# Recurrent stage: the gated state input is transposed into one fixed buffer that feeds the step, and GpSimd files a copy for the output phase

A Trainium2 kernel in raw Bass, reviewed for correctness before it was run.

## The reference

~~~python
import numpy as np
import jax
import jax.numpy as jnp
def _softmax(x, axis=-1):
    return jax.nn.softmax(x, axis=axis)
def _gelu(x):
    return jax.nn.gelu(x, approximate=True)
def _silu(x):
    return jax.nn.silu(x)
def _sigmoid(x):
    return jax.nn.sigmoid(x)
def _layernorm(x, axis=-1, eps=1e-05):
    m = jnp.mean(x, axis=axis, keepdims=True)
    v = jnp.var(x, axis=axis, keepdims=True)
    return (x - m) / jnp.sqrt(v + eps)
def _scatter_add(tgt, idx, src, axis=0):
    return tgt.at[idx].add(src)
def _segment_sum(src, seg, n):
    return jax.ops.segment_sum(src, seg, n)
kernel_name = 'mk_adaln_ffn_d2_seqx_r2_535917'
def setup_inputs(seed: int=0):
    np.random.seed(seed)
    _w = jnp.asarray
    def _rec_inputs():
        import jax
        import jax.numpy as jnp
        _rk = jax.random.key(seed)
        x = -0.0002928 + 1 * jax.random.normal(jax.random.fold_in(_rk, 1), (32, 128, 512), jnp.float32)
        _lenS = 128 - jax.random.randint(jax.random.fold_in(_rk, 7), (32,), 0, max(1, 128 // 4) + 1, jnp.int32)
        _lenS2 = 128 - jax.random.randint(jax.random.fold_in(_rk, 8), (32,), 0, max(1, 128 // 4) + 1, jnp.int32)
        cond_1024 = 0.000887014 + 1.03683 * jax.random.normal(jax.random.fold_in(_rk, 11), (32, 512), jnp.float32)
        itok_BxS_2_50255 = jax.random.randint(jax.random.fold_in(_rk, 12), (32, 128), 2, 25128, jnp.int32)
        return (x, cond_1024, itok_BxS_2_50255)
    x, cond_1024, itok_BxS_2_50255 = _rec_inputs()
    def _L0_cond_setup():
        import jax, jax.numpy as jnp
        import numpy as np
        TOP_K = 2
        N_EXPERTS = 8
        N_SHARED = 1
        EPS = 1e-09
        key = jax.random.key(seed)
        ks = jax.random.split(key, 10)
        B, T, d = (2, 1024, 512)
        h_s, h_r, E = (1024, 256, N_EXPERTS)
        return {'x': jax.random.normal(ks[0], (B, T, d), jnp.float32), 't_emb': jax.random.normal(ks[1], (B, d), jnp.float32), 'router_w': jax.random.normal(ks[2], (E, d), jnp.float32) * 0.01, 'router_t_w': jax.random.normal(ks[3], (E, d), jnp.float32) * 0.01, 'router_bias': jnp.zeros((E,), jnp.float32), 'sw1': jax.random.normal(ks[4], (h_s, d), jnp.float32) * 0.02, 'sw3': jax.random.normal(ks[5], (h_s, d), jnp.float32) * 0.02, 'sw2': jax.random.normal(ks[6], (d, h_s), jnp.float32) * 0.02, 'rw1': jax.random.normal(ks[7], (E, h_r, d), jnp.float32) * 0.02, 'rw2': jax.random.normal(ks[8], (E, d, h_r), jnp.float32) * 0.02}
    _L0_cond_all = _L0_cond_setup()
    _L0_cond_in = {k: v for k, v in _L0_cond_all.items() if k in ('router_w', 'router_t_w', 'router_bias', 'sw1', 'sw3', 'sw2', 'rw1', 'rw2')}
    del _L0_cond_all
    def _L0_ffn_setup():
        import jax, jax.numpy as jnp
        import numpy as np
        B, S, H = (8, 2048, 512)
        NAV = 128
        E = 8
        F = 2 * H
        key = jax.random.key(seed)
        ks = jax.random.split(key, 12)
        def w(k, shape, fan_in):
            return jax.random.normal(k, shape, dtype=jnp.float32) / np.sqrt(fan_in)
        return {'hidden_states': jax.random.normal(ks[0], (B, S, H), dtype=jnp.float32), 'Wp1': w(ks[1], (H, NAV), H), 'bp1': jnp.zeros((NAV,), jnp.float32), 'Wp2': w(ks[2], (NAV, E), NAV), 'bp2': jnp.zeros((E,), jnp.float32), 'W1': w(ks[3], (E, H, F), H), 'b1': jnp.zeros((E, F), jnp.float32), 'W2': w(ks[4], (E, F, H), F), 'b2': jnp.zeros((E, H), jnp.float32), 'Wo': w(ks[5], (H, H), H), 'bo': jnp.zeros((H,), jnp.float32)}
    _L0_ffn_all = _L0_ffn_setup()
    _L0_ffn_in = {k: v for k, v in _L0_ffn_all.items() if k in ('Wp1', 'bp1', 'Wp2', 'bp2', 'W1', 'b1', 'W2', 'b2', 'Wo', 'bo')}
    del _L0_ffn_all
    def _L1_cond_setup():
        import jax, jax.numpy as jnp
        import numpy as np
        HASH_PRIME = 5099
        MIN_CAPACITY = 4
        key = jax.random.key(seed)
        ks = jax.random.split(key, 8)
        B, T, D, F, E = (8, 1024, 512, 1024, 16)
        return {'x': jax.random.normal(ks[0], (B, T, D), dtype=jnp.float32), 'token_ids': jax.random.randint(ks[1], (B, T), 0, 50257, dtype=jnp.int32), 'shift_state': jax.random.normal(ks[2], (B, D), dtype=jnp.float32), 'time_maa_k': jax.random.uniform(ks[3], (D,), dtype=jnp.float32), 'time_maa_r': jax.random.uniform(ks[4], (D,), dtype=jnp.float32), 'w_recept': jax.random.normal(ks[5], (D, D), dtype=jnp.float32) * 0.02, 'w_key': jax.random.normal(ks[6], (E, D, F), dtype=jnp.float32) * 0.02, 'w_value': jax.random.normal(ks[7], (E, F, D), dtype=jnp.float32) * 0.02}
    _L1_cond_all = _L1_cond_setup()
    _L1_cond_in = {k: v for k, v in _L1_cond_all.items() if k in ('time_maa_k', 'time_maa_r', 'w_recept', 'w_key', 'w_value')}
    del _L1_cond_all
    def _L1_ffn_setup():
        import jax, jax.numpy as jnp
        import numpy as np
        from jax import lax
        T, B, I, M, O = (128, 64, 512, 512, 512)
        def _xavier(key, shape):
            fan_out, fan_in = shape
            limit = float(np.sqrt(6.0 / (fan_in + fan_out)))
            return jax.random.uniform(key, shape, jnp.float32, -limit, limit)
        key = jax.random.key(seed)
        ks = jax.random.split(key, 9)
        x = jax.random.normal(ks[0], (T, B, I), jnp.float32)
        return {'x': x, 'wf': _xavier(ks[1], (M, I)), 'uf': _xavier(ks[2], (M, M)), 'bf': jnp.zeros((M,), jnp.float32), 'wi': _xavier(ks[3], (M, I)), 'ui': _xavier(ks[4], (M, M)), 'bi': jnp.zeros((M,), jnp.float32), 'wc': _xavier(ks[5], (M, I)), 'uc': _xavier(ks[6], (M, M)), 'bc': jnp.zeros((M,), jnp.float32), 'wo': _xavier(ks[7], (O, I)), 'uo': _xavier(ks[8], (O, M)), 'bo': jnp.zeros((O,), jnp.float32), 'in_c': jnp.zeros((M,), jnp.float32)}
    _L1_ffn_all = _L1_ffn_setup()
    _L1_ffn_in = {k: v for k, v in _L1_ffn_all.items() if k in ('wf', 'uf', 'bf', 'wi', 'ui', 'bi', 'wc', 'uc', 'bc', 'wo', 'uo', 'bo', 'in_c')}
    del _L1_ffn_all
    return {'x': x, 'cond_1024': cond_1024, 'itok_BxS_2_50255': itok_BxS_2_50255, 'L0_cond_router_w': _L0_cond_in['router_w'], 'L0_cond_router_t_w': _L0_cond_in['router_t_w'], 'L0_cond_router_bias': _L0_cond_in['router_bias'], 'L0_cond_sw1': _L0_cond_in['sw1'], 'L0_cond_sw3': _L0_cond_in['sw3'], 'L0_cond_sw2': _L0_cond_in['sw2'], 'L0_cond_rw1': _L0_cond_in['rw1'], 'L0_cond_rw2': _L0_cond_in['rw2'], 'L0_ffn_Wp1': _L0_ffn_in['Wp1'], 'L0_ffn_bp1': _L0_ffn_in['bp1'], 'L0_ffn_Wp2': _L0_ffn_in['Wp2'], 'L0_ffn_bp2': _L0_ffn_in['bp2'], 'L0_ffn_W1': _L0_ffn_in['W1'], 'L0_ffn_b1': _L0_ffn_in['b1'], 'L0_ffn_W2': _L0_ffn_in['W2'], 'L0_ffn_b2': _L0_ffn_in['b2'], 'L0_ffn_Wo': _L0_ffn_in['Wo'], 'L0_ffn_bo': _L0_ffn_in['bo'], 'L1_cond_time_maa_k': _L1_cond_in['time_maa_k'], 'L1_cond_time_maa_r': _L1_cond_in['time_maa_r'], 'L1_cond_w_recept': _L1_cond_in['w_recept'], 'L1_cond_w_key': _L1_cond_in['w_key'], 'L1_cond_w_value': _L1_cond_in['w_value'], 'L1_ffn_wf': _L1_ffn_in['wf'], 'L1_ffn_uf': _L1_ffn_in['uf'], 'L1_ffn_bf': _L1_ffn_in['bf'], 'L1_ffn_wi': _L1_ffn_in['wi'], 'L1_ffn_ui': _L1_ffn_in['ui'], 'L1_ffn_bi': _L1_ffn_in['bi'], 'L1_ffn_wc': _L1_ffn_in['wc'], 'L1_ffn_uc': _L1_ffn_in['uc'], 'L1_ffn_bc': _L1_ffn_in['bc'], 'L1_ffn_wo': _L1_ffn_in['wo'], 'L1_ffn_uo': _L1_ffn_in['uo'], 'L1_ffn_bo': _L1_ffn_in['bo'], 'L1_ffn_in_c': _L1_ffn_in['in_c']}
def reference(x, cond_1024, itok_BxS_2_50255, L0_cond_router_w, L0_cond_router_t_w, L0_cond_router_bias, L0_cond_sw1, L0_cond_sw3, L0_cond_sw2, L0_cond_rw1, L0_cond_rw2, L0_ffn_Wp1, L0_ffn_bp1, L0_ffn_Wp2, L0_ffn_bp2, L0_ffn_W1, L0_ffn_b1, L0_ffn_W2, L0_ffn_b2, L0_ffn_Wo, L0_ffn_bo, L1_cond_time_maa_k, L1_cond_time_maa_r, L1_cond_w_recept, L1_cond_w_key, L1_cond_w_value, L1_ffn_wf, L1_ffn_uf, L1_ffn_bf, L1_ffn_wi, L1_ffn_ui, L1_ffn_bi, L1_ffn_wc, L1_ffn_uc, L1_ffn_bc, L1_ffn_wo, L1_ffn_uo, L1_ffn_bo, L1_ffn_in_c):
    import jax
    import jax.numpy as jnp
    def _L0_cond_ref(x, t_emb, router_w, router_t_w, router_bias, sw1, sw3, sw2, rw1, rw2):
        import jax, jax.numpy as jnp
        import numpy as np
        TOP_K = 2
        N_EXPERTS = 8
        N_SHARED = 1
        EPS = 1e-09
        B, T, C = x.shape
        N = B * T
        x_flat = x.reshape(N, C)
        shared_out = jnp.einsum('nh,dh->nd', jax.nn.silu(x_flat @ sw1.T) * (x_flat @ sw3.T), sw2)
        t_bias = t_emb @ router_t_w.T
        t_bias_flat = jnp.broadcast_to(t_bias[:, None, :], (B, T, N_EXPERTS)).reshape(N, N_EXPERTS)
        s = jax.nn.sigmoid((x_flat @ router_w.T + t_bias_flat).astype(jnp.float32))
        sel_scores = s + router_bias
        _, topk_idx = jax.lax.top_k(sel_scores, TOP_K)
        s_sel = jnp.take_along_axis(s, topk_idx, axis=1)
        denom = jnp.sum(s_sel, axis=1, keepdims=True)
        gates = jnp.where(denom > EPS, s_sel / (denom + EPS), 1.0 / TOP_K).astype(x.dtype)
        combine = jnp.sum(gates[:, :, None] * jax.nn.one_hot(topk_idx, N_EXPERTS, dtype=x.dtype), axis=1)
        H = jax.nn.gelu(jnp.einsum('nd,ehd->enh', x_flat, rw1), approximate=False)
        O = jnp.einsum('enh,edh->end', H, rw2)
        routed_out = jnp.einsum('end,ne->nd', O, combine)
        out = (shared_out + routed_out) / (N_SHARED + TOP_K)
        return out.reshape(B, T, C)
    def _L0_ffn_ref(hidden_states, Wp1, bp1, Wp2, bp2, W1, b1, W2, b2, Wo, bo):
        import jax, jax.numpy as jnp
        import numpy as np
        B, S, H = (8, 2048, 512)
        NAV = 128
        E = 8
        F = 2 * H
        last = hidden_states[:, -1, :]
        logits = jax.nn.gelu(last @ Wp1 + bp1, approximate=False) @ Wp2 + bp2
        action_probs = jax.nn.softmax(logits, axis=-1)
        sel = jnp.argmax(action_probs, axis=-1)
        w1 = W1[sel]
        w2 = W2[sel]
        h = jax.nn.gelu(jnp.einsum('bsh,bhf->bsf', hidden_states, w1) + b1[sel][:, None, :], approximate=False)
        reasoned = jnp.einsum('bsf,bfh->bsh', h, w2) + b2[sel][:, None, :]
        out = reasoned @ Wo + bo
        return hidden_states + 0.3 * out
    def _L1_cond_ref(x, token_ids, shift_state, time_maa_k, time_maa_r, w_recept, w_key, w_value):
        import jax, jax.numpy as jnp
        import numpy as np
        HASH_PRIME = 5099
        MIN_CAPACITY = 4
        B, T, D = x.shape
        E = w_key.shape[0]
        N = B * T
        C = max(MIN_CAPACITY, N // E)
        xprev = jnp.concatenate([shift_state[:, None, :], x[:, :-1]], axis=1)
        dxprev = xprev - x
        xk = x + dxprev * time_maa_k
        xr = x + dxprev * time_maa_r
        e_idx = token_ids.reshape(N).astype(jnp.int32) * HASH_PRIME % E
        onehot = (e_idx[:, None] == jnp.arange(E, dtype=jnp.int32)[None, :]).astype(jnp.int32)
        pos = jnp.take_along_axis(jnp.cumsum(onehot, axis=0), e_idx[:, None], axis=1)[:, 0] - 1
        keep = pos < C
        slot = jnp.where(keep, e_idx * C + pos, E * C)
        xk_flat = xk.reshape(N, D)
        buf = jnp.zeros((E * C + 1, D), dtype=x.dtype).at[slot].set(xk_flat)
        expert_in = buf[:E * C].reshape(E, C, D)
        h = jnp.square(jax.nn.relu(jnp.einsum('ecd,edf->ecf', expert_in, w_key)))
        expert_out = jnp.einsum('ecf,efd->ecd', h, w_value)
        out_pad = jnp.concatenate([expert_out.reshape(E * C, D), jnp.zeros((1, D), dtype=x.dtype)], axis=0)
        y = out_pad[slot].reshape(B, T, D)
        r = jax.nn.sigmoid(jnp.einsum('btd,ed->bte', xr, w_recept))
        return r * y
    def _L1_ffn_ref(x, wf, uf, bf, wi, ui, bi, wc, uc, bc, wo, uo, bo, in_c):
        import jax, jax.numpy as jnp
        import numpy as np
        from jax import lax
        T, B, I, M, O = (128, 64, 512, 512, 512)
        def _xavier(key, shape):
            fan_out, fan_in = shape
            limit = float(np.sqrt(6.0 / (fan_in + fan_out)))
            return jax.random.uniform(key, shape, jnp.float32, -limit, limit)
        batch = x.shape[1]
        c0 = jnp.broadcast_to(in_c, (batch, in_c.shape[0]))
        def step(c, xt):
            ft = jax.nn.sigmoid(xt @ wf.T + c @ uf.T + bf)
            it = jax.nn.sigmoid(xt @ wi.T + c @ ui.T + bi)
            gt = jnp.tanh(xt @ wc.T + c @ uc.T + bc)
            c = ft * c + it * gt
            return (c, None)
        c_final, _ = lax.scan(step, c0, x)
        h = jnp.tanh(jnp.einsum('tbi,oi->tbo', x, wo) + c_final @ uo.T + bo)
        return h
    x = x + _L0_ffn_ref(_L0_cond_ref(x, cond_1024, L0_cond_router_w, L0_cond_router_t_w, L0_cond_router_bias, L0_cond_sw1, L0_cond_sw3, L0_cond_sw2, L0_cond_rw1, L0_cond_rw2), L0_ffn_Wp1, L0_ffn_bp1, L0_ffn_Wp2, L0_ffn_bp2, L0_ffn_W1, L0_ffn_b1, L0_ffn_W2, L0_ffn_b2, L0_ffn_Wo, L0_ffn_bo)
    x = x + _L1_ffn_ref(_L1_cond_ref(x, itok_BxS_2_50255, cond_1024, L1_cond_time_maa_k, L1_cond_time_maa_r, L1_cond_w_recept, L1_cond_w_key, L1_cond_w_value), L1_ffn_wf, L1_ffn_uf, L1_ffn_bf, L1_ffn_wi, L1_ffn_ui, L1_ffn_bi, L1_ffn_wc, L1_ffn_uc, L1_ffn_bc, L1_ffn_wo, L1_ffn_uo, L1_ffn_bo, L1_ffn_in_c)
    return x
_drawn_inputs = setup_inputs
def setup_inputs(seed=0):
    import zlib
    import numpy as np
    out = dict(_drawn_inputs(seed))
    spreads = {'L0_cond_router_bias': (0.0, 0.434),
     'L0_ffn_bp1': (0.0, 0.1),
     'L0_ffn_bp2': (0.0, 0.1),
     'L0_ffn_b1': (0.0, 0.568),
     'L0_ffn_b2': (0.0, 0.268),
     'L0_ffn_bo': (0.0, 0.27),
     'L1_ffn_bf': (0.0, 0.1),
     'L1_ffn_bi': (0.0, 0.302),
     'L1_ffn_bc': (0.0, 0.1),
     'L1_ffn_bo': (0.0, 0.1),
     'L1_ffn_in_c': (0.0, 0.305)}
    factors = {'cond_1024': 3.667,
     'L0_cond_router_w': 5.308,
     'L0_cond_router_t_w': 3.873,
     'L0_ffn_Wp1': 3.877,
     'L0_ffn_W1': 8.0,
     'L0_ffn_W2': 3.856,
     'L1_cond_time_maa_r': 8.0,
     'L1_cond_w_recept': 4.668,
     'L1_ffn_wf': 8.0,
     'L1_ffn_wi': 8.0}
    for name, (base, spread) in spreads.items():
        noise = np.random.default_rng([zlib.crc32(name.encode()), seed]).standard_normal(out[name].shape)
        drawn = base * np.exp(spread * noise) if base else spread * noise
        out[name] = jnp.asarray(drawn.astype(out[name].dtype))
    for name, factor in factors.items():
        out[name] = (out[name] * factor).astype(out[name].dtype)
    return out
~~~

## The kernel before

This version passed the check below.

Parts that the change does not touch are left out, as marked.

~~~python
import concourse.bass as bass
from concourse import mybir
from contextlib import ExitStack
FP32 = mybir.dt.float32
FP32R = mybir.dt.float32r
BF16 = mybir.dt.bfloat16
I32 = mybir.dt.int32
U32 = mybir.dt.uint32
ALU = mybir.AluOpType
ACT = mybir.ActivationFunctionType
AX = mybir.AxisListType.X
P = 128
NB = 32
NTOK = NB * P
D = 512
DC = D // P
HS = 1024
HC = HS // P
HR = 256
RC = HR // P
ER = 8
EH = 16
CAP = NTOK // EH
RT = 2 * NTOK // P + ER
NSLOT = RT * P
SLOT1, SLOT2, SLOTH, GATE1, GATE2, TOKEN = range(6)
REC = 6
EARLY = 5
ROUTED_BYTES = ER * 4 * HS * 4
AHEAD_BYTES = 4 * D * 4
UNITS = 6
STATE_BYTES = (2 * D + 2 * UNITS * HS + 2 * D + D) * 4
EPS = 1e-9
DVE_BIG = 3.0e38
NW = 3
CHECKED = (40, 48, 56, 64, RT)
CHOICE_BYTES = DC * D * 4
FIRST_BYTES = (D + 16) * 4
HALF_BYTES = NW * DC * 2 * HS * 4
# ... lines 40 to 80 left out
def load_places(eng, dst, places, sem):
    for g in range(P // 32):
        eng.dma_start(dst[32 * g:32 * g + 32, 0:4], places[:, g].rearrange("(s t) -> t s", t=32),
                      allow_slow_non_contiguous=True).then_inc(sem, 16)
def turn_quarters(dve, dst, src):
    return dve.transpose(dst.rearrange("p k (s t) -> p k s t", t=32), src.rearrange("p (s k a) -> p k s a", s=4, a=32))
def sems(nc, ctx, prefix, names):
    own = {n[1:]: nc.alloc_semaphore(prefix + n[1:]) for n in names.split() if n[0] == "~"}
    names = " ".join(n for n in names.split() if n[0] != "~")
    made = {n: ctx.enter_context(nc.semaphore(prefix + n)) for n in names.split()}
# ... lines 91 to 100 left out
def stage_shared(nc, ins, d, keep):
    G = 8
    TG = NB // G
    NU = 12
    d["w"] = nc.dram_tensor("mid_w", [2 * ER + 2, P, DC, 2, HS], FP32, kind="Internal").ap()
    raw_experts = ins["rw"].rearrange("e p (l n) -> p e l n", l=2)
    keep["table"] = nc.alloc_sbuf_tensor("table", [1, 4, NB], I32, side="right")
    keep["rec"] = nc.alloc_sbuf_tensor("first_rec", [P, REC], I32, side="right")
    keep["unused_by"] = nc.alloc_sbuf_tensor("unused_by", [1, 2, len(CHECKED)], I32, side="right")
# ... lines 110 to 121 left out
    with ExitStack() as ctx:
        right = lambda n, s, t=FP32: ctx.enter_context(nc.sbuf_tensor("s1_" + n, s, t, side="right"))
        sb = lambda n, s, t=FP32: ctx.enter_context(nc.sbuf_tensor("s1_" + n, s, t))
        ps = lambda n, s, t=FP32: ctx.enter_context(nc.psum_tensor("s1_" + n, s, t))
        S = sems(nc, ctx, "s1_", "const ~hash_const ~late_const ~x_in0 ~x_in1 logits_t logits_sum logits bias_ps bias "
# ... lines 127 to 178 left out
        NPAIR = 2 * TG
# ... lines 180 to 196 left out
        COLUMNS = ((0, 0), (0, 1), (1, 0), (1, 1))
# ... lines 198 to 213 left out
        PARTS = [(w, k) for w in ("w1", "w2") for k in range(DC)]
        NPART = len(PARTS)
        POINTS = HC + TG
# ... lines 217 to 292 left out
        def _(act):
            for k in range(DC):
                act.dma_start(columns[0][0][:, k], ins["sw"][k, :, 0:D]).then_inc(S[f"first_w{k}"], 16)
            for dst, src, name in ((rt_w[:], ins["rt_w"], "const"), (cond_t[:], ins["cond_t"], "const"),
                                   (r_w[:], ins["r_w"], "const"), (tri_f[:], ins["c_tri"], "const"),
                                   (ident[:], ins["c_ident"], "const")):
                act.dma_start(dst, src).then_inc(S[name], 16)
            def x_hi(g):
                act.wait_ge(S["xt_in"], g * 16)
                wait_for(act, S["gu"], g * HC)
# ... lines 303 to 373 left out
            for g in range(G):
                chunks(g)
                if g + 1 < G:
                    x_hi(g + 1)
                o_out(g)
        @block.vector
        def _(dve):
# ... lines 381 to 395 left out
            hid = hash_id[:]
            def x_lo(g):
                dve.wait_ge(S["xt_hi"], g + DC)
                dve.tensor_tensor(xt_lo[:], x_raw, xt_hi[:], ALU.subtract).then_inc(S["xt_lo"], 1)
# ... lines 400 to 606 left out
            slots()
            x_lo(1)
            for point in range(HC, POINTS):
                if is_part(0, point):
                    part_lo(part_at(0, point))
            places()
            for g in range(1, G):
# ... lines 614 to 634 left out
                if g + 1 < G:
                    x_lo(g + 1)
                for point in range(HC, POINTS):
                    if is_part(g, point):
# ... lines 639 to 773 left out
def stage_routed(nc, ins, d, keep):
    with ExitStack() as ctx:
        sb = lambda n, s, t=FP32: ctx.enter_context(nc.sbuf_tensor("s2_" + n, s, t))
        ps = lambda n, s, t=FP32: ctx.enter_context(nc.psum_tensor("s2_" + n, s, t))
        S = sems(nc, ctx, "s2_", "w_in5 w_in6 w_in7 w_hi w_lo wo_in0 wo_in1 wo_hi wo_lo tx x_hi x_lo mm1 "
                 "gelu th h_hi h_lo mm2 o_ready ~o_out0 ~o_out1 ~o_out2 ~o_out3 "
                 "~s4_rec_in0 ~s4_shared_in ~s4_x_in ~s4_params_in ~s4_first_w10 ~s4_first_w11 ~s4_first_w20 ~s4_first_w21 "
                 "y_ready rec_in shared_in params_in ~rows_in dve turned turned_read nav nav_gelu logits shifted prob_e "
                 "key key_turned key_read logits_read ordered")
        E = keep["early"]
# ... lines 784 to 789 left out
        ctx.enter_context(nc.sbuf_tensor("s2_loaded_ahead", [P, (ROUTED_BYTES + AHEAD_BYTES) // 4], FP32, side="right"))
        right = lambda n, s, t=FP32: ctx.enter_context(nc.sbuf_tensor("s2_" + n, s, t, side="right"))
        NI = 4
        x_hi = sb("x_hi", [P, 2, DC, P], FP32R)
        x_lo = sb("x_lo", [P, 2, DC, P], FP32R)
        h = sb("h", [P, 2, HR])
        ht_hi = sb("ht_hi", [P, 2, RC, P], FP32R)
# ... lines 797 to 800 left out
        WO_AT = (5, 10)
        CHOICE = 2
# ... lines 803 to 805 left out
        LATE = [(e, layer) for e in range(EARLY, ER) for layer in range(2)]
        LATE_AT = 2
# ... lines 808 to 840 left out
        def _(sp):
# ... lines 842 to 846 left out
            for dst, src in ((wp1[:], ins["wp1"]), (wp2[:], ins["wp2"]), (bp1[:], ins["bp1"]),
                             (bp2[:], ins["bp2"].partition_broadcast(NB)), (number[:], ins["c_eight"]),
                             (batch_no[:], ins["c_batch"])):
                sp.dma_start(dst, src).then_inc(S["params_in"], 16)
            def store(i):
                sp.wait_ge(S["o_ready"], i + 1)
                sp.dma_start(d["routed"][i * P:(i + 1) * P], o_sb[:, i % NI]).then_inc(S[f"o_out{i % NI}"], 16)
            def load(i):
                if i == WO_AT[0] + DC - 1:
                    sp.wait_ge(S["wo_lo"], DC)
                    sp.dma_start(wo_raw[:], ins["square"][1]).then_inc(S["wo_in1"], 16)
                if i == WO_AT[1] + DC - 1:
                    sp.wait_ge(S["wo_lo"], 2 * DC)
                    sp.wait_ge(E["rec_out"], 16)
                    sp.dma_start(rec[:], d["rec"][:, P - 1, :]).then_inc(S["rec_in"], 16)
                    sp.dma_start(shared, d["shared"][:, P - 1, :]).then_inc(S["shared_in"], 16)
                if i == CHECKED[0] - 4:
# ... lines 864 to 891 left out
        def _(pool):
            for i in range(NI, RT):
# ... lines 894 to 897 left out
                if i == ER + 2 * NI + 2 + CHOICE:
                    pool.wait_ge(S["rec_in"], 16)
                    pool.wait_ge(S["wo_lo"], 2 * DC)
                    for n in range(NI):
                        pool.wait_ge(S[f"o_out{n}"], 16 * ER // NI)
# ... lines 903 to 907 left out
        def _(act):
            def x_hi_(i):
                act.wait_ge(S["tx"], i + 1)
                wait_for(act, S["mm1"], i - 1)
                act.activation(x_hi[:, i % 2], tx_ps[i % 2][:], ACT.Copy).then_inc(S["x_hi"], 1)
            def gelu(i):
                act.wait_ge(S["mm1"], i + 1)
# ... lines 915 to 924 left out
            def late_hi(i):
                n = i - LATE_AT
                if 0 <= n < len(LATE):
                    e, layer = LATE[n]
                    act.wait_ge(S[f"w_in{e}"], 16)
                    act.activation(w[:, e, layer, 0], w_raw[e][:, layer, 1], ACT.Copy).then_inc(S["w_hi"], 1)
            def wo_hi(i):
                if i in wo_piece:
                    m, k = wo_piece[i]
                    if k == 0:
                        act.wait_ge(S[f"wo_in{m}"], 16)
                    act.activation(keep["wo_hi"][:, m, k], quarter(wo_raw)[:, k], ACT.Copy).then_inc(S["wo_hi"], 1)
            def choose(i):
                i -= CHOICE
# ... lines 939 to 944 left out
                if i == 25:
                    act.wait_ge(S["shifted"], 1)
                    act.activation(v[:, 1], v[:, 0], ACT.Exp, accum_out=c[:, 1:2]).then_inc(S["prob_e"], 1)
            straight(RT, [(1, x_hi_), (2, gelu), (3, o_copy), (2, h_hi), (0, late_hi), (3, wo_hi), (0, choose)])
        @block.vector
        def _(dve):
# ... lines 951 to 958 left out
            def x_lo_(i):
                dve.wait_ge(S["x_hi"], i + 1)
                dve.tensor_tensor(x_lo[:, i % 2], tx_ps[i % 2][:], x_hi[:, i % 2], ALU.subtract).then_inc(S["x_lo"], 1)
            def h_lo(i):
                dve.wait_ge(S["h_hi"], i + 1)
                dve.tensor_tensor(ht_lo[:, i % 2], th_ps[i % 2], ht_hi[:, i % 2], ALU.subtract).then_inc(S["h_lo"], 1)
            def late_lo(i):
                n = i - LATE_AT
                if 0 <= n < len(LATE):
                    e, layer = LATE[n]
                    dve.wait_ge(S["w_hi"], n + 1)
                    dve.tensor_tensor(w[:, e, layer, 1], w_raw[e][:, layer, 1], w[:, e, layer, 0],
                                      ALU.subtract).then_inc(S["w_lo"], 1)
            def wo_lo(i):
                if i in wo_piece:
                    m, k = wo_piece[i]
                    dve.wait_ge(S["wo_hi"], DC * m + k + 1)
                    dve.tensor_tensor(keep["wo_lo"][:, m, k], quarter(wo_raw)[:, k], keep["wo_hi"][:, m, k],
                                      ALU.subtract).then_inc(S["wo_lo"], 1)
            new, rank, halves = turn_f[:, 0], turn_f[:, 1], turn_f[:, 2:4]
            run_no, later, is_last = run_f[:, 0], run_f[:, 1], run_f[:, 2]
            def combine():
                dve.wait_ge(S["params_in"], 16 * 6)
                dve.wait_ge(S["shared_in"], 16)
                dve.wait_ge(S["rows_in"], 32)
# ... lines 984 to 1035 left out
            def choose(i):
# ... lines 1037 to 1058 left out
                if i == 33:
                    next_runs()
            straight(RT, [(1, x_lo_), (2, h_lo), (0, late_lo), (3, wo_lo), (0, choose)])
        @block.tensor
        def _(pe):
            now = {}
            CHOSEN = {20: "turned_read", 22: "nav_gelu", 24: "logits_read", 28: "key_read"}
# ... lines 1066 to 1069 left out
            def turn_x(i):
                pe.wait_ge(E[f"tile_in{i % NI}"], i // NI * 16 + 16)
                wait_for(pe, S["x_lo"], i - 1)
                for k in range(DC):
                    mm = pe.transpose(tx_ps[i % 2][:, k], x[:, i % NI, k * P:(k + 1) * P], ident[:])
                mm.then_inc(S["tx"], 1)
            def up(i):
                pe.wait_ge(S["x_lo"], i + 1)
                if EARLY <= i < ER:
                    pe.wait_ge(S["w_lo"], 2 * (i - EARLY) + 1)
                wait_for(pe, S["gelu"], i - 1)
                for k in range(DC):
                    c = slice(k * HR, (k + 1) * HR)
                    mm = product(pe, h_ps[i % 2][:], (x_hi[:, i % 2, k], x_lo[:, i % 2, k]),
                                 (weights(i, 0, 0, c), weights(i, 0, 1, c)), k == 0, k == DC - 1)
                mm.then_inc(S["mm1"], 1)
# ... lines 1086 to 1130 left out
def stage_ffn(nc, ins, d, keep):
    with ExitStack() as ctx:
        sb = lambda n, s, t=FP32: ctx.enter_context(nc.sbuf_tensor("s4_" + n, s, t))
        ps = lambda n, s, t=FP32: ctx.enter_context(nc.psum_tensor("s4_" + n, s, t))
        S = sems(nc, ctx, "s4_", "rec_in1 hrec_in0 hrec_in1 ~routed1_in ~routed2_in b1_in b2_in "
# ... lines 1136 to 1139 left out
        R = keep["routed"]
        S = S | {n: R["s4_" + n] for n in ("rec_in0", "shared_in", "x_in", "params_in", "first_w10", "first_w11", "first_w20", "first_w21")}
# ... lines 1142 to 1147 left out
        right = lambda n, s, t=FP32: ctx.enter_context(nc.sbuf_tensor("s4_" + n, s, t, side="right"))
# ... lines 1149 to 1178 left out
        shift = sb("shift", [P, P])
        wo_hi, wo_lo = keep["wo_hi"], keep["wo_lo"]
        x1 = sb("x1", [P, D])
        xr = sb("xr", [P, D])
# ... lines 1183 to 1205 left out
        def _(sp):
            def load_rec(i, n, turn):
# ... lines 1208 to 1210 left out
                wait_for(sp, S["y"], i - 1)
                sp.dma_start(rec[:, n], d["rec"][b]).then_inc(S[f"rec_in{n}"], 16)
            def load_shared(i, n, turn):
                if isinstance(i, int) and i == 0:
# ... lines 1215 to 1265 left out
        def _(pool):
            def gather(i, n, turn):
                if isinstance(i, int) and i == 0:
                    for m in range(4):
                        pool.wait_ge(R[f"o_out{m}"], 16 * RT // 4)
                pool.wait_ge(S[f"rec_in{n}"], turn * 16 + 16)
                for k, slot in enumerate((SLOT1, SLOT2)):
                    wait_apart(pool, S[("part_y", "y")[k]], i)
# ... lines 1274 to 1394 left out
        def _(dve):
# ... lines 1396 to 1426 left out
            def combine(i, n, turn):
                dve.wait_ge(S[f"rec_in{n}"], turn * 16 + 16)
                dve.wait_ge(S["shared_in"], i * 16 + 16)
                dve.wait_ge(S["routed1_in"], i * 16 + 16)
# ... lines 1431 to 1488 left out
        def _(pe):
# ... lines 1490 to 1554 left out
            def square(out, m, parts, name):
                for k in range(DC):
                    mm = product(pe, out, (parts[0][:, k], parts[1][:, k]), (wo_hi[:, m, k], wo_lo[:, m, k]),
                                 k == 0, k == DC - 1)
                mm.then_inc(S[name], 1)
# ... lines 1560 to 1590 left out
def stage_hashed(nc, ins, d, keep):
    with ExitStack() as ctx:
        sb = lambda n, s, t=FP32: ctx.enter_context(nc.sbuf_tensor("s5_" + n, s, t))
        ps = lambda n, s, t=FP32: ctx.enter_context(nc.psum_tensor("s5_" + n, s, t))
        S = sems(nc, ctx, "s5_", "w1_in w2_in w1_hi w1_lo w2_hi w2_lo tx0 tx1 x_hi0 x_hi1 x_lo0 x_lo1 "
                 "g_in g_hi g_lo h_ps pos relu h_hi h_lo mm2 o_ready0 o_ready1 ~o_out0 ~o_out1 "
                 "rec_in r_in c_in c_turned c_hi u_in u_hi u_lo u_again_in")
        keep["hashed"] = S
        ident = keep["ident"]
        F = keep["ffn"]
        S = S | {f"x_in{m}": F[f"first_hash{m}"] for m in range(2)}
        at = nc.sbuf_top
        ahead = lambda n, s, past, t=FP32: nc.alloc_sbuf_tensor_at("s6_" + n, s, t, offset=at - past * 4)
        keep["c"] = ahead("c", [P, D], D)
        keep["r"] = ahead("r", [P, D], 2 * D)
# ... lines 1606 to 1609 left out
        right = lambda n, s, t=FP32: ctx.enter_context(nc.sbuf_tensor("s5_" + n, s, t, side="right"))
        GP = 3 * DC * D // EH
# ... lines 1612 to 1616 left out
        w1_lo, w1_hi, w1_raw = keep["w1_lo"], keep["w1_hi"], keep["w1_raw"]
        x_hi = right("x_hi", [P, DC, CAP], FP32R)
        o_1 = right("o_1", [P, D])
        w2_raw = right("w2_raw", [P, DC, HS])
        w2_hi = right("w2_hi", [P, DC, HS], FP32R)
        x_lo = right("x_lo", [P, DC, CAP], FP32R)
        o_0 = right("o_0", [P, D])
        o_sb = [o_0, o_1]
        NST = 4
        staged = right("staged", [P, NST, HS])
        w2_lo = sb("w2_lo", [P, DC, HS], FP32R)
        NQ = 4
# ... lines 1629 to 1641 left out
        def _(sp):
# ... lines 1643 to 1661 left out
            def load_ahead(e):
                if isinstance(e, int) and e == EH - 1:
                    sp.wait_ge(F["r_out"], 16 * NB)
                    sp.dma_start(staged[:], ins["gate_w"][0:NST].rearrange("u p n -> p u n")).then_inc(S["u_in"], 16)
                    sp.wait_ge(keep["early"]["quarter_out"], 16)
                    load_places(sp, first_rec, d["hash_quarter"][0], S["rec_in"])
                    for m in range(2):
                        sp.wait_ge(S[f"tx{m}"], EH)
                    sp.dma_start(first_c[:], ins["in_c"].partition_broadcast(P)).then_inc(S["c_in"], 16)
                    load_by_quarters(sp, first_r, d["r"][0], S["r_in"])
            def load_last_units(e):
                if isinstance(e, int) and e == EH - 1:
# ... lines 1674 to 1682 left out
            sp.wait_ge(S["o_out0"], 16 * EH)
            sp.wait_ge(S["rec_in"], 64)
            sp.wait_ge(S["r_in"], 64)
        @block.scalar
        def _(act):
# ... lines 1688 to 1700 left out
            def x_hi_(m):
                def stage(e):
                    act.wait_ge(S[f"tx{m}"], e + 1)
                    wait_for(act, S["h_ps"], NQ * e)
                    act.activation(x_hi[:, :, rows(m)], tx_ps[m][:], ACT.Copy).then_inc(S[f"x_hi{m}"], 1)
                return stage
            def relu(q):
# ... lines 1708 to 1750 left out
        def _(dve):
# ... lines 1752 to 1775 left out
            def x_lo_(m):
                def stage(e):
                    dve.wait_ge(S[f"x_hi{m}"], e + 1)
                    dve.tensor_tensor(x_lo[:, :, rows(m)], tx_ps[m][:], x_hi[:, :, rows(m)],
                                      ALU.subtract).then_inc(S[f"x_lo{m}"], 1)
                return stage
            def unit_lo(first, end):
# ... lines 1783 to 1790 left out
                if isinstance(e, int) and e == EH - 1:
                    dve.wait_ge(S["c_hi"], 1)
                    dve.tensor_tensor(keep["c_lo"][:], tx_ps[0][:], keep["c_hi"][:], ALU.subtract)
            w1 = lambda c0, c1: split_w("w1", w1_raw, w1_hi, w1_lo, c0, c1)
            w2 = lambda c0, c1: split_w("w2", w2_raw, w2_hi, w2_lo, c0, c1)
            software_pipeline(dve, EH, [
                (2, g_lo), (1, w2(0, 2)), (1, relu2(0)), (1, w2(2, 3)), (1, relu2(1)), (1, h_lo(0)), (1, w2(3, 4)),
                (1, unit_lo(0, 1)), (1, relu2(2)), (1, h_lo(1)), (1, unit_lo(1, 2)), (1, relu2(3)), (1, h_lo(2)),
                (1, h_lo(3)), (1, unit_lo(2, 4)), (1, state_lo), (1, unit_lo(4, UNITS)), (0, x_lo_(0)), (0, x_lo_(1)),
                (0, w1(0, 4))])
        @block.tensor
        def _(pe):
            def turn_x(m):
                def stage(e):
                    pe.wait_ge(S[f"x_in{m}"], e * 16 + 16)
                    wait_for(pe, S[f"x_lo{m}"], e)
                    for k in range(DC):
                        mm = pe.transpose(tx_ps[m][:, k], x[:, m, k * P:(k + 1) * P], ident[:])
                    mm.then_inc(S[f"tx{m}"], 1)
                return stage
            def up(q):
                def stage(e):
                    if q == 0:
                        for m in range(2):
                            pe.wait_ge(S[f"x_lo{m}"], e + 1)
                        wait_for(pe, S["w1_lo"], (e + 1 - done["w1"]) * DC)
                    wait_for(pe, S["relu"], NQ * (e - 1) + q + 1)
                    for c in range(2):
                        chunk = slice((2 * q + c) * P, (2 * q + c + 1) * P)
                        for k in range(DC):
                            mm = product(pe, h_ps[q][:, c], (w1_hi[:, k, chunk], w1_lo[:, k, chunk]),
                                         (x_hi[:, k], x_lo[:, k]), k == 0, k == DC - 1)
                    mm.then_inc(S["h_ps"], 1)
                return stage
            def down(m):
                def stage(e):
                    wait_for(pe, S[f"o_ready{m}"], e)
                    for k in range(HC):
                        if k % 2 == 0:
                            pe.wait_ge(S["w2_lo"], e * DC + k // 2 + 1)
                            pe.wait_ge(S["h_lo"], NQ * e + k // 2 + 1)
                        mm = product(pe, o_ps[m][:], (ht_hi[:, k, rows(m)], ht_lo[:, k, rows(m)]),
                                     (w2_chunk(w2_hi, k), w2_chunk(w2_lo, k)), k == 0, k == HC - 1)
                    mm.then_inc(S["mm2"], 1)
                return stage
            def turn_state(e):
                if isinstance(e, int) and e == EH - 1:
                    pe.wait_ge(S["c_in"], 16)
                    pe.wait_ge(S["x_lo0"], EH)
                    for k in range(DC):
                        mm = pe.transpose(tx_ps[0][:, k], first_c[:, k * P:(k + 1) * P], ident[:])
                    mm.then_inc(S["c_turned"], 1)
            software_pipeline(pe, EH, [
                (1, up(0)), (1, up(1)), (1, up(2)), (1, up(3)), (1, turn_state), (0, turn_x(0)), (0, turn_x(1)), (1, down(0)),
                (1, down(1))])
def stage_recurrent(nc, ins, d, keep, out):
    with ExitStack() as ctx:
        sb = lambda n, s, t=FP32: ctx.enter_context(nc.sbuf_tensor("s6_" + n, s, t))
        ps = lambda n, s, t=FP32: ctx.enter_context(nc.psum_tensor("s6_" + n, s, t))
        S = sems(nc, ctx, "s6_", "params_in wo_in wo_hi wo_lo rec_in ~y_in r_in r_sig x2 x2t x_hi x_lo xpart "
                 "gates added acted ig fc c tc c_hi c_lo late_in uo_in ct_ready const_ps const "
                 "p_hi p_lo p_ps p_add p_tanh x1_in0 x1_in1 x1_in2 x1_in3 p_out out0 out1 out2 out3")
        H = keep["hashed"]
        ctx.enter_context(nc.sbuf_tensor("s6_loaded_ahead", [P, STATE_BYTES // 4], FP32, side="right"))
        NG = 3
        G_G, G_I, G_F = range(NG)
        ident = keep["ident"]
        wx_hi, wx_lo = keep["wx_hi"], keep["wx_lo"]
        u = keep["u"]
        state_w = lambda part, g, k: u[:, 2 * g + k // 2, part, (k % 2) * D:(k % 2 + 1) * D]
        raw = sb("raw", [P, 2, HS])
        uo = raw[:].rearrange("p u (k n) -> p (u k) n", n=D)
        wo_hi, wo_lo = wx_hi[:, 0], wx_lo[:, 0]
        x2t = sb("x2t", [P, NB, DC, P])
        bias = sb("bias", [P, NG, D])
        bo = sb("bo", [P, D])
        gate = sb("gate", [P, NG, D])
        c, c_hi, c_lo = keep["c"], keep["c_hi"], keep["c_lo"]
        x_hi = sb("x_hi", [P, 2, DC, P], FP32R)
        x_lo = sb("x_lo", [P, 2, DC, P], FP32R)
        rec, r = keep["rec"], keep["r"]
        y = sb("y", [P, D])
        x2 = sb("x2", [P, D])
        ct = x2
        g_ps = [[ps(f"g{n}_{g}", [P, D]) for g in range(NG)] for n in range(2)]
        tc_ps = ps("tc_ps", [P, DC, P])
        NO = 4
        EARLY_P = 3
        c_x1 = [bias[:, 0], bias[:, 1], bias[:, 2], gate[:, 0]]
        p_out = [r[:], y[:], gate[:, 1], c[:]]
        p_sum = [x2[:], gate[:, 2]]
        p_ps = [g_ps[n % 2][n // 2][:] for n in range(NO)]
        block = ctx.enter_context(nc.Block(no_gpsimd_drain=True))
        @block.sync
        def _(sp):
            def load(i):
                wait_for(sp, S["x2"], i)
                load_places(sp, rec, d["hash_quarter"][i], S["rec_in"])
                load_by_quarters(sp, r, d["r"][i], S["r_in"])
            sp.wait_ge(S["y_in"], 64)
            for g in range(NG):
                sp.dma_start(bias[:, g], ins["gate_bias"][g].partition_broadcast(P)).then_inc(S["params_in"], 16)
            load(1)
            load(2)
            sp.dma_start(bo[:], ins["bo_r"].partition_broadcast(P)).then_inc(S["late_in"], 16)
            sp.dma_start(raw[:], ins["gate_w"][UNITS:UNITS + 2].rearrange("u p n -> p u n")).then_inc(S["wo_in"], 16)
            with sp.Fori(3, NB) as i:
                load(i)
            sp.wait_ge(S["wo_lo"], 1)
            sp.dma_start(raw[:].rearrange("p u n -> p (u n)"), ins["uo"]).then_inc(S["uo_in"], 16)
            def load_x1(i, n, turn):
                wait_for(sp, S["p_out"], i - NO + 1)
                sp.dma_start(c_x1[n], d["x1"][i]).then_inc(S[f"x1_in{n}"], 16)
            def store(i, n, turn):
                sp.wait_ge(S["p_out"], i + 1)
                sp.dma_start(out[i], p_out[n]).then_inc(S[f"out{n}"], 16)
            sp.wait_ge(S["c"], NB)
            software_pipeline(sp, NB, [(0, load_x1), (3, store)], NO)
            for n in range(NO):
                sp.wait_ge(S[f"out{n}"], 16 * NB // NO)
        @block.gpsimd
        def _(pool):
            def fetch(i):
                wait_for(pool, S["rec_in"], i * 64)
                wait_apart(pool, S["x2"], i)
                for s in range(4):
                    pool.indirect_dma_start(y[:, s * P:(s + 1) * P], None, d["hash_out"].rearrange("s (g c) -> (s g) c", c=P),
                                            bass.IndirectOffsetOnAxis(rec[:, s:s + 1].bitcast(U32), 0)
                                            ).then_inc(S["y_in"], 16)
                pool.wait_ge(S["y_in"], i * 64 + 64)
                pool.wait_ge(S["r_sig"], i + 1)
                wait_for(pool, S["x2t"], i)
                pool.tensor_tensor(x2[:], y[:], r[:], ALU.mult).then_inc(S["x2"], 1)
            for m in range(2):
                pool.wait_ge(H[f"o_out{m}"], 16 * EH)
            fetch(0)
            with pool.Fori(1, NB) as i:
                fetch(i)
        @block.scalar
        def _(act):
            def r_sigmoid(i):
                wait_for(act, S["r_in"], i * 64)
                act.activation(r[:], r[:], ACT.Sigmoid).then_inc(S["r_sig"], 1)
            def x_parts(i, n, turn):
                act.wait_ge(S["x2t"], i + 1)
                wait_apart(act, S["xpart"], (i - 1) * NG)
                act.activation(x_hi[:, n], x2t[:, i], ACT.Copy).then_inc(S["x_hi"], 1)
            def gates(i, n, turn):
                for g, f in ((G_G, ACT.Tanh), (G_I, ACT.Sigmoid), (G_F, ACT.Sigmoid)):
                    act.wait_ge(S["added"], i * NG + g + 1)
                    act.activation(gate[:, g], gate[:, g], f).then_inc(S["acted"], 1)
            def p_hi(i, n, turn, early=False):
                if isinstance(i, int) and i < NO and not early:
                    return
                wait_apart(act, S["p_ps"], i - 1)
                act.activation(x_hi[:, n], x2t[:, i], ACT.Copy).then_inc(S["p_hi"], 1)
            def before_output(i, n, turn):
                if isinstance(i, int) and i == NB - 1:
                    act.wait_ge(S["wo_in"], 16)
                    act.wait_ge(S["xpart"], NB * NG)
                    act.activation(wo_hi.rearrange("p k n -> p (k n)"), raw[:].rearrange("p u n -> p (u n)"),
                                   ACT.Copy).then_inc(S["wo_hi"], 1)
                    act.wait_ge(S["x2t"], NB)
                    for t in range(2):
                        p_hi(t, t, 0, early=True)
            def c_part(s):
                if isinstance(s, int) and s == NB:
                    return
                act.wait_ge(S["tc"], s)
                act.activation(c_hi[:], tc_ps[:], ACT.Copy).then_inc(S["c_hi"], 1)
            software_pipeline(act, NB, [
                (0, lambda i, n, turn: r_sigmoid(i)), (2, before_output), (2, gates),
                (2, lambda i, n, turn: c_part(i + 1)), (0, x_parts)], 2)
            p_hi(2, 0, 1, early=True)
            act.wait_ge(S["tc"], NB)
            act.activation(ct[:], tc_ps[:].rearrange("p k n -> p (k n)"), ACT.Copy).then_inc(S["ct_ready"], 1)
            p_hi(3, 1, 1, early=True)
            def p_tanh(i, n, turn):
                act.wait_ge(S["p_add"], i + 1)
                act.activation(p_sum[n], p_sum[n], ACT.Tanh).then_inc(S["p_tanh"], 1)
            software_pipeline(act, NB, [(0, p_hi), (2, p_tanh)], 2)
        @block.vector
        def _(dve):
            def turn_x(i, n, turn):
                dve.wait_ge(S["x2"], i + 1)
                turn_quarters(dve, x2t[:, i], x2[:]).then_inc(S["x2t"], 1)
            def x_lo_(i, n, turn):
                dve.wait_ge(S["x_hi"], i + 1)
                dve.tensor_tensor(x_lo[:, n], x2t[:, i], x_hi[:, n], ALU.subtract).then_inc(S["x_lo"], 1)
            def gates(i, n, turn):
                if isinstance(i, int) and i == 0:
                    dve.wait_ge(S["params_in"], 48)
                for g in (G_G, G_I, G_F):
                    if isinstance(i, int) and i == 0:
                        dve.wait_ge(S["xpart"], g + 1)
                    else:
                        dve.wait_ge(S["gates"], (i - 1) * NG + g + 1)
                    wait_for(dve, S["c"], i)
                    dve.tensor_tensor(gate[:, g], g_ps[n][g][:], bias[:, g], ALU.add).then_inc(S["added"], 1)
                dve.wait_ge(S["acted"], i * NG + 2)
                dve.tensor_tensor(gate[:, G_I], gate[:, G_I], gate[:, G_G], ALU.mult).then_inc(S["ig"], 1)
                dve.wait_ge(S["acted"], i * NG + 3)
                dve.tensor_tensor(gate[:, G_F], gate[:, G_F], c[:], ALU.mult).then_inc(S["fc"], 1)
                dve.wait_ge(S["ig"], i + 1)
                dve.wait_ge(S["fc"], i + 1)
                wait_for(dve, S["tc"], i)
                dve.tensor_tensor(c[:], gate[:, G_F], gate[:, G_I], ALU.add).then_inc(S["c"], 1)
            def p_lo(i, n, turn, early=False):
                if isinstance(i, int) and i < EARLY_P and not early:
                    return
                n = n % 2
                dve.wait_ge(S["p_hi"], i + 1)
                dve.tensor_tensor(x_lo[:, n], x2t[:, i], x_hi[:, n], ALU.subtract).then_inc(S["p_lo"], 1)
            def p_lo_rest(i, n, turn):
                if not isinstance(i, int) or i > EARLY_P:
                    p_lo(i, n, turn)
            def before_output(i, n, turn):
                if isinstance(i, int) and i == NB - 1:
                    dve.wait_ge(S["wo_hi"], 1)
                    dve.tensor_tensor(wo_lo.rearrange("p k n -> p (k n)"), raw[:].rearrange("p u n -> p (u n)"),
                                      wo_hi.rearrange("p k n -> p (k n)"), ALU.subtract).then_inc(S["wo_lo"], 1)
                    for t in range(2):
                        p_lo(t, t, 0, early=True)
            def c_part(s):
                if isinstance(s, int) and s == NB:
                    return
                dve.wait_ge(S["c_hi"], s)
                dve.tensor_tensor(c_lo[:], tc_ps[:], c_hi[:], ALU.subtract).then_inc(S["c_lo"], 1)
            software_pipeline(dve, NB, [(0, turn_x), (2, before_output), (2, gates), (2, lambda i, n, turn: c_part(i + 1)), (0, x_lo_)], 2)
            p_lo(2, 2, 0, early=True)
            p_lo(3, 3, 0)
            dve.wait_ge(S["late_in"], 16)
            dve.wait_ge(S["const_ps"], 1)
            dve.tensor_tensor(bo[:], g_ps[0][2][:], bo[:], ALU.add).then_inc(S["const"], 1)
            dve.wait_ge(S["const"], 1)
            def p_add(i, n, turn):
                dve.wait_ge(S["p_ps"], i + 1)
                wait_for(dve, S["p_out"], i - 1)
                dve.tensor_tensor(p_sum[n % 2], p_ps[n], bo[:], ALU.add).then_inc(S["p_add"], 1)
            def p_out_(i, n, turn):
                dve.wait_ge(S["p_tanh"], i + 1)
                dve.wait_ge(S[f"x1_in{n}"], turn * 16 + 16)
                wait_for(dve, S[f"out{n}"], turn * 16)
                dve.tensor_tensor(p_out[n], p_sum[n % 2], c_x1[n], ALU.add).then_inc(S["p_out"], 1)
            software_pipeline(dve, NB, [(2, p_add), (0, p_lo_rest), (3, p_out_)], NO)
        @block.tensor
        def _(pe):
            def x_part(gs):
                def stage(i, n, turn):
                    pe.wait_ge(S["x_lo"], i + 1)
                    for g in gs:
                        wait_for(pe, S["added"], (i - 2) * NG + g + 1)
                        for k in range(DC):
                            at_zero = isinstance(i, int) and i == 0
                            mm = product(pe, g_ps[n][g][:], (x_hi[:, n, k], x_lo[:, n, k]),
                                         (wx_hi[:, g, k], wx_lo[:, g, k]), k == 0 and not at_zero,
                                         k == DC - 1 and at_zero)
                        mm.then_inc(S["xpart"], 1)
                return stage
            def first_c_part(parts):
# ... lines 2051 to 2069 left out
            def p(i, n, turn, early=False):
# ... lines 2071 to 2076 left out
                for k in range(DC):
                    mm = product(pe, p_ps[n], (x_hi[:, n % 2, k], x_lo[:, n % 2, k]), (wo_hi[:, k], wo_lo[:, k]),
                                 k == 0, k == DC - 1)
                mm.then_inc(S["p_ps"], 1)
            def first_outputs(i, n, turn):
                if isinstance(i, int) and i == NB - 1:
                    pe.wait_ge(S["wo_lo"], 1)
                    pe.wait_ge(S["added"], i * NG + 1)
                    for t in range(2):
# ... lines 2086 to 2098 left out
SHAPES = {
# ... lines 2100 to 2167 left out
def build(nc, ins, out):
    with ExitStack() as ctx:
        dram = lambda n, s, t=FP32: nc.dram_tensor("mid_" + n, s, t, kind="Internal").ap()
# ... lines 2171 to 2174 left out
        keep = {"ident": ctx.enter_context(nc.sbuf_tensor("ident", [P, P], FP32)),
                "route": ctx.enter_context(nc.sbuf_tensor("route", [P, 2, RT], I32)),
                "order": ctx.enter_context(nc.sbuf_tensor("order", [1, 3, NB], I32))}
        stage_shared(nc, ins, d, keep)
        with ExitStack() as two:
            for n in ("wo_hi", "wo_lo"):
                keep[n] = two.enter_context(nc.sbuf_tensor(n, [P, 2, DC, D], FP32R))
# ... lines 2182 to 2184 left out
        with ExitStack() as two:
            for n in ("wx_hi", "wx_lo"):
                keep[n] = two.enter_context(nc.sbuf_tensor(n, [P, 3, DC, D], FP32R))
            stage_hashed(nc, ins, d, keep)
            stage_recurrent(nc, ins, d, keep, out)
def kernel(**inputs):
# ... lines 2191 to 2196 left out
    ins = {n: nc.dram_tensor("in_" + n, shape, dtype, kind="ExternalInput").ap() for n, (shape, dtype) in SHAPES.items()}
    out = nc.dram_tensor("out", [NB, P, D], FP32, kind="ExternalOutput").ap()
# ... lines 2199 to 2201 left out
~~~

## The change

The gate product is now formed in place in `y`, and VectorE transposes it into the fixed tile `x2`. The high and low matmul parts of a step read `x2_turned` directly instead of a register-indexed slice of `x2t`. GpSimd then copies the transposed tile into `x2t[:, i]` and counts it on a new semaphore `kept`, so that the output phase can read all 32 tiles later.

~~~diff
--- before.py
+++ after.py
@@ -1846,9 +1846,9 @@
 def stage_recurrent(nc, ins, d, keep, out):
     with ExitStack() as ctx:
         sb = lambda n, s, t=FP32: ctx.enter_context(nc.sbuf_tensor("s6_" + n, s, t))
         ps = lambda n, s, t=FP32: ctx.enter_context(nc.psum_tensor("s6_" + n, s, t))
-        S = sems(nc, ctx, "s6_", "params_in wo_in wo_hi wo_lo rec_in ~y_in r_in r_sig x2 x2t x_hi x_lo xpart "
+        S = sems(nc, ctx, "s6_", "params_in wo_in wo_hi wo_lo rec_in ~y_in r_in r_sig x2 x2t kept x_hi x_lo xpart "
                  "gates added acted ig fc c tc c_hi c_lo late_in uo_in ct_ready const_ps const "
                  "p_hi p_lo p_ps p_add p_tanh x1_in0 x1_in1 x1_in2 x1_in3 p_out out0 out1 out2 out3")
         H = keep["hashed"]
         ctx.enter_context(nc.sbuf_tensor("s6_loaded_ahead", [P, STATE_BYTES // 4], FP32, side="right"))
@@ -1870,8 +1870,9 @@
         x_lo = sb("x_lo", [P, 2, DC, P], FP32R)
         rec, r = keep["rec"], keep["r"]
         y = sb("y", [P, D])
         x2 = sb("x2", [P, D])
+        x2_turned = x2[:].rearrange("p (k n) -> p k n", k=DC)
         ct = x2
         g_ps = [[ps(f"g{n}_{g}", [P, D]) for g in range(NG)] for n in range(2)]
         tc_ps = ps("tc_ps", [P, DC, P])
         NO = 4
@@ -1911,17 +1912,18 @@
         @block.gpsimd
         def _(pool):
             def fetch(i):
                 wait_for(pool, S["rec_in"], i * 64)
-                wait_apart(pool, S["x2"], i)
+                wait_apart(pool, S["x2t"], i)
                 for s in range(4):
                     pool.indirect_dma_start(y[:, s * P:(s + 1) * P], None, d["hash_out"].rearrange("s (g c) -> (s g) c", c=P),
                                             bass.IndirectOffsetOnAxis(rec[:, s:s + 1].bitcast(U32), 0)
                                             ).then_inc(S["y_in"], 16)
                 pool.wait_ge(S["y_in"], i * 64 + 64)
                 pool.wait_ge(S["r_sig"], i + 1)
-                wait_for(pool, S["x2t"], i)
-                pool.tensor_tensor(x2[:], y[:], r[:], ALU.mult).then_inc(S["x2"], 1)
+                pool.tensor_tensor(y[:], y[:], r[:], ALU.mult).then_inc(S["x2"], 1)
+                pool.wait_ge(S["x2t"], i + 1)
+                pool.tensor_copy(x2t[:, i].rearrange("p k n -> p (k n)"), x2[:]).then_inc(S["kept"], 1)
             for m in range(2):
                 pool.wait_ge(H[f"o_out{m}"], 16 * EH)
             fetch(0)
             with pool.Fori(1, NB) as i:
@@ -1933,9 +1935,9 @@
                 act.activation(r[:], r[:], ACT.Sigmoid).then_inc(S["r_sig"], 1)
             def x_parts(i, n, turn):
                 act.wait_ge(S["x2t"], i + 1)
                 wait_apart(act, S["xpart"], (i - 1) * NG)
-                act.activation(x_hi[:, n], x2t[:, i], ACT.Copy).then_inc(S["x_hi"], 1)
+                act.activation(x_hi[:, n], x2_turned, ACT.Copy).then_inc(S["x_hi"], 1)
             def gates(i, n, turn):
                 for g, f in ((G_G, ACT.Tanh), (G_I, ACT.Sigmoid), (G_F, ACT.Sigmoid)):
                     act.wait_ge(S["added"], i * NG + g + 1)
                     act.activation(gate[:, g], gate[:, g], f).then_inc(S["acted"], 1)
@@ -1949,9 +1951,9 @@
                     act.wait_ge(S["wo_in"], 16)
                     act.wait_ge(S["xpart"], NB * NG)
                     act.activation(wo_hi.rearrange("p k n -> p (k n)"), raw[:].rearrange("p u n -> p (u n)"),
                                    ACT.Copy).then_inc(S["wo_hi"], 1)
-                    act.wait_ge(S["x2t"], NB)
+                    act.wait_ge(S["kept"], NB)
                     for t in range(2):
                         p_hi(t, t, 0, early=True)
             def c_part(s):
                 if isinstance(s, int) and s == NB:
@@ -1972,12 +1974,13 @@
         @block.vector
         def _(dve):
             def turn_x(i, n, turn):
                 dve.wait_ge(S["x2"], i + 1)
-                turn_quarters(dve, x2t[:, i], x2[:]).then_inc(S["x2t"], 1)
+                wait_for(dve, S["kept"], i)
+                turn_quarters(dve, x2_turned, y[:]).then_inc(S["x2t"], 1)
             def x_lo_(i, n, turn):
                 dve.wait_ge(S["x_hi"], i + 1)
-                dve.tensor_tensor(x_lo[:, n], x2t[:, i], x_hi[:, n], ALU.subtract).then_inc(S["x_lo"], 1)
+                dve.tensor_tensor(x_lo[:, n], x2_turned, x_hi[:, n], ALU.subtract).then_inc(S["x_lo"], 1)
             def gates(i, n, turn):
                 if isinstance(i, int) and i == 0:
                     dve.wait_ge(S["params_in"], 48)
                 for g in (G_G, G_I, G_F):
~~~

## The check

The check is the build for the chip, then a run in the instruction-level simulator with its race detector on. The run must end, and the outputs must be finite and agree with the reference within bounds. The ways it can end:

A. it passes
B. a data race: two accesses to the same memory (SBUF, PSUM or DRAM) that nothing orders, a PSUM bank conflict among them
C. a semaphore race: a wait that different increments can meet, or an increment or clear that is not ordered with a wait and can change what the wait sees
D. deadlock or hang: instructions wait on each other for ever, whether the build finds the cycle, the simulator stops, or the run times out
E. NaN or inf turns up in an output or on the way
F. wrong values: finite, but they differ from the reference by more than the check allows
G. a read of memory that was never written or still holds another tile's data, or an access out of bounds
H. the build refuses the kernel: no space, an operand or instruction that the hardware rules do not allow, or a check of the builder such as low-precision accumulation
I. the chip stops the program with an error

## The review, before the run

Shapes come first. `x2_turned` is `[P, DC, P]`, the same shape as `x2t[:, i]`. `turn_quarters` therefore gets the same destination layout as before, and its source `y[:]` is `[P, 512]` like the old `x2[:]`. The pool copy flattens `x2t[:, i]` to `[P, 512]` against `x2[:]`, with matching order. It is an fp32 copy, so values do not change.

**`y`.**
- The four gathers write it, and the product waits on `y_in >= 64(i+1)` and `r_sig >= i+1`.
- VectorE reads it after `x2 >= i+1`.
- The next gathers come after pool's wait for `x2t >= i+1`, so the transpose has finished reading. The changed `wait_apart(pool, S["x2t"], i)` says the same again.

**`r` and `rec`.** SP reloads them after `x2 >= i`. That still means the product is done, and pool waited for the gathers before the product.

**`x2` is the risky buffer.** It now has one writer per trip, `turn_x`, and three readers.
- Pool's copy of trip i is closed by `wait_for(dve, S["kept"], i)` at the next transpose, which asks for i+1 on that trip.
- ScalarE's `x_parts(i)` is closed by VectorE program order. `x_lo_(i)` waits for `x_hi >= i+1`, and it is the last stage of trip i, ahead of `turn_x(i+1)`.
- VectorE's own `x_lo_(i)` reads `x2` and is followed at once by `turn_x(i+1)`, which overwrites it. No semaphore covers this pair: neither `x2 >= i+2` nor `kept >= i+1` implies that `x_lo_(i)` completed.

That last pair is a write after a read on one in-order engine. The Trainium skill (VectorE: DVE Perf Modes) measures same-engine read-after-write as unsafe, but reports no such failure for write after read. Each real read-after-write here is covered: `x_lo_` reads `x2` after `x_hi`, which itself waited for `x2t`.

A detector that ignores queue order would report this pair. `p_add` does carry such a wait, on `p_out`. The wait on `c` in `gates` proves less, because from step 1 on `gates` already implies it through the transposed state. This pair deserves the least trust.

**`ct = x2`.** ScalarE overwrites `x2` after the loop. `before_output` has by then waited for `xpart >= 96`, which requires the last `x_lo`, and for `kept >= 32`. All readers are done.

**`x2t`.** Pool writes 32 distinct slices, one `kept` each.
- ScalarE's first output read follows `act.wait_ge(S["kept"], NB)`, and later `p_hi` calls follow it in queue order.
- VectorE's `p_lo` waits for `p_hi`, so it inherits that order.
- The step itself no longer reads `x2t`, so no slice is read before it is written.

**`p_out[1] = y`, `p_sum[0] = x2`.** Both are reused only after the constant-term chain, well behind the last transpose and copy.

**Deadlock.** For trip i the order is product, transpose, copy. The product needs the gather, which needs `x2t >= i`. The transpose needs `kept >= i`, which comes from the previous copy. The copy needs only `x2t >= i+1`. Pool itself never waits on `x_lo`, `xpart` or `c`, and what stands ahead of `x2t` and `r_sig` in the queues of VectorE and ScalarE needs only earlier trips, so no cycle forms. At trip 0 the `kept` and gather waits ask for zero.

**Semaphores.** `kept` has pool as its only incrementer and ends at 32. `x2` and `x2t` also keep a single incrementer each, and all waits are monotone. One more name in a list of 41 should not strain the semaphores available.

**Space and engine rules.** There is no new SBUF tile and no PSUM change. GpSimd touches only SBUF, and the register-indexed slice has the same form other engines used before. `x_lo_`'s inputs both span partitions from 0.

Chances: A 0.57, B 0.33, C 0.02, D 0.02, E 0.01, F 0.02, G 0.01, H 0.02, I 0.00.

Forecast: A

## The result

The version failed with a data race.

~~~text
RaceCondition: Single-core race (core 0)
WRITE(s6_x2) without proper synchronization with prior op READ(s6_x2) which is DVE instruction #1421, but this WRITE is only synchronized with DVE instructions through #1420.
Prior Instruction I-22107 : DVE TensorTensor wait:S[s6_x_hi]>=1 out=[dt.float32r@s6_x_lo_set:[[1024, 128], [1, 512]]] in=[dt.float32@s6_x2_set:[[512, 128], [1, 512]], dt.float32r@s6_x_hi_set:[[1024, 128], [1, 512]]] op=AluOpType.subtract  update:S[s6_x_lo]++1
Current Instruction I-22110 : DVE StreamTranspose wait:S[s6_kept]>=1 out=[dt.float32@s6_x2_set:[[512, 128], [1, 512]]] in=[dt.float32@s6_y_set:[[512, 128], [32, 4], [128, 4], [1, 32]]]  update:S[s6_x2t]++1
~~~

## The repair

A later version passed the same check. Against the failing version:

~~~diff
--- before.py
+++ after.py
@@ -1970,18 +1970,19 @@
             def p_tanh(i, n, turn):
                 act.wait_ge(S["p_add"], i + 1)
                 act.activation(p_sum[n], p_sum[n], ACT.Tanh).then_inc(S["p_tanh"], 1)
             software_pipeline(act, NB, [(0, p_hi), (2, p_tanh)], 2)
         @block.vector
         def _(dve):
             def turn_x(i, n, turn):
                 dve.wait_ge(S["x2"], i + 1)
                 wait_for(dve, S["kept"], i)
+                wait_for(dve, S["x_lo"], i)
                 turn_quarters(dve, x2_turned, y[:]).then_inc(S["x2t"], 1)
             def x_lo_(i, n, turn):
                 dve.wait_ge(S["x_hi"], i + 1)
                 dve.tensor_tensor(x_lo[:, n], x2_turned, x_hi[:, n], ALU.subtract).then_inc(S["x_lo"], 1)
             def gates(i, n, turn):
                 if isinstance(i, int) and i == 0:
                     dve.wait_ge(S["params_in"], 48)
                 for g in (G_G, G_I, G_F):
                     if isinstance(i, int) and i == 0:
~~~

## Why

The fault lies between two instructions that VectorE issues one after the other.

`x_lo_` reads the shared tile with `dve.tensor_tensor(x_lo[:, n], x2_turned, x_hi[:, n], ALU.subtract)`. On the next trip `turn_x` overwrites that tile with `turn_quarters(dve, x2_turned, y[:])`. Nothing that `turn_x` waits for follows the completion of the subtract.

**Before the change** the pair did not exist. `turn_x` wrote `x2t[:, i]` and `x_lo_` read the same slice, and each trip had its own slice. Moving both to `x2_turned` turned 32 places into one and created a write after a read on every trip after the first.

**The trips in the message.** The prior instruction waits for `s6_x_hi>=1`. In `x_lo_` that wait is `i + 1`, so it is trip 0. The current instruction waits for `s6_kept>=1`. In `turn_x` that wait is `i`, so it is trip 1. In the list given to `software_pipeline`, `turn_x` is first and `x_lo_` last, both at offset 0, and `gates` has offset 2. VectorE's order therefore starts `turn_x(0)`, `x_lo_(0)`, `turn_x(1)`.

**What `turn_x(1)` knows.**
- `kept >= 1` comes from pool's copy, which waited for `x2t >= 1`. That count comes from `turn_x(0)`.
- `x2 >= 2` comes from pool's second product, which comes after the same copy in pool's program. It also waits for gathers and for `r_sig`, and neither of those waits for `x_lo_(0)`.

Both chains end at `turn_x(0)`. The completion of `x_lo_(0)`, one instruction later, is counted only on `x_lo`, and `turn_x` does not wait on that. This fits "DVE instruction #1421, but this WRITE is only synchronized with DVE instructions through #1420". That #1420 is `turn_x(0)` is read from the code's order; the message does not name it. The detector gave no credit here for VectorE's queue order between the two.

**The repair** adds one line to `turn_x`: `wait_for(dve, S["x_lo"], i)`. `x_lo_` is the only stage that increments `x_lo`, once a trip, since the output phase counts on `p_lo`. So `x_lo >= i` means that `x_lo_(0)` to `x_lo_(i-1)` have completed. On trip 1 it asks for 1, which is what the reported reader posts. `x_lo_(i-1)` stands ahead of `turn_x(i)` in VectorE's program, so the wait cannot close a cycle. It is a real ordering of the write behind the read, and the later version passed.

**Lines that have nothing to do with it.** `wait_for(dve, S["kept"], i)` guards pool's read of `x2` and stays in the repaired version, but it says nothing about VectorE's read. ScalarE's read of `x2_turned` was already ordered, because `x_lo_`, which stands before the next `turn_x` in the queue, waits for `x_hi`. The in-place product in `y`, the `x2t` waits on pool and `act.wait_ge(S["kept"], NB)` are the same in the repaired version.

The evidence does not settle what the wait costs in time, nor whether the simulated values would have been right without it. Only the first conflict is shown; that trips 2 to 31 would conflict likewise follows from the code and was not run.

## On a chip

Not settled: nothing shown measures a VectorE write that follows a VectorE read of the same bytes. The Trainium skill (VectorE: DVE Perf Modes) says that the flush between two operations does not make a same-engine read-after-write safe, but its measurements are of reads that come too early, and here the later instruction is the writer. If the transpose did overtake the subtract, `x_lo` would be formed from the next step's data and the gates would silently be wrong.

## The review in hindsight

The review found the exact pair, wrote "No semaphore covers this pair", gave it the least trust, and still chose A, with 0.33 on B. The step that went wrong is this: the skill "measures same-engine read-after-write as unsafe, but reports no such failure for write after read." Silence about the chip was taken as evidence about the check. That the detector credits queue order was assumed, although the next paragraph noted that one "that ignores queue order would report this pair".

The code pointed to the answer. `p_add` has `wait_for(dve, S["p_out"], i - 1)`, where VectorE alone increments `p_out`. That wait protects `p_sum[n % 2]` from being overwritten before `p_out_` of two trips earlier has read it. It is a wait by VectorE on its own count for a write after a read, in a kernel that had passed the same check. The review mentioned this line and then passed over it, turning to the weaker case of `c` in `gates`. Weighed properly, `p_add` showed the kernel's practice, and `turn_x` lacked its counterpart, a wait on `x_lo`.

## What to carry to other kernels

When a change replaces one slice per trip by one fixed buffer, list every reader of that buffer, those on the writer's own engine included, and find for each compute reader a semaphore that the reader itself or a later compute instruction of its engine posts and the next write waits for, directly or through a chain of other waits, or an explicit drain that does the same. In this report the check's race detector gave no credit for program order on VectorE, so a read followed by an overwrite on that engine needs a wait or an explicit drain that proves the read complete. Follow each wait back to the last instruction that it proves complete: here both `kept` and `x2` stopped one instruction short of the reader.
